# A change to a kernel

A Trainium2 kernel in raw Bass. Each change is traced through the code before it is run; then its result is given, and at the end why.

## The inputs

From the reference program:

~~~python
kernel_name = 'mk_sandwich_d1_jaxref_r8_f4ca7e'
~~~

The reference program's inputs, by name, type and shape:

~~~text
L0_attn_x: float32 [8, 512, 128]
L0_attn_w_q: float32 [16, 64, 128]
L0_attn_w_k: float32 [16, 64, 128]
L0_attn_w_v: float32 [16, 64, 128]
L0_attn_w_o: float32 [1024, 128]
L0_ffn_wqkv: float32 [2, 128, 1536]
L0_ffn_q_scale: float32 [2, 64]
L0_ffn_k_scale: float32 [2, 64]
L0_ffn_wo: float32 [2, 512, 128]
L0_ffn_ln_g: float32 [2, 128]
L0_ffn_ln_b: float32 [2, 128]
L0_ffn_w1: float32 [2, 128, 682]
L0_ffn_b1: float32 [2, 682]
L0_ffn_w2: float32 [2, 341, 128]
L0_ffn_b2: float32 [2, 128]
~~~

## The kernel

This version passes the check below. Parts that the changes do not touch are left out, as marked.

~~~python
from contextlib import ExitStack
import numpy as np
import concourse.bass as bass
from concourse import mybir
F32 = mybir.dt.float32
F32R = mybir.dt.float32r
F16 = mybir.dt.float16
BF16 = mybir.dt.bfloat16
ALU = mybir.AluOpType
ACT = mybir.ActivationFunctionType
AX = mybir.AxisListType
P = 128
BATCH, T, C = 8, 512, 128
NT = T // P
# ... lines 15 to 17 left out
LH, LD = 8, 64
LPAIRS = LH // 2
INNER = LH * LD
# ... lines 21 to 23 left out
EPS = 1e-5
MASKED = -1e30
SW = [P * (j + 1) for j in range(NT)]
SO = [sum(SW[:j]) for j in range(NT)]
SCORES = sum(SW)
# ... lines 29 to 35 stand in the diff
    def at(self, it, n):
        if isinstance(it, tuple):
            l, b = it
            return l * (BATCH * self.per + self.over) + b * self.per + (n + self.credit)
        return it * self.per + (n + self.credit)
class Steps:
    def __init__(self, eng, raised):
        self.eng, self.raised, self.n, self.it = eng, raised, 0, 0
    def start(self, it):
        self.it, self.n = it, 0
    def did(self, ins):
        ins.then_inc(self.raised.sem, 1)
        self.n += 1
    def settle(self):
        self.eng.wait_ge(self.raised.sem, self.raised.at(self.it, self.n))
    def end(self):
        assert self.n == self.raised.per, (self.n, self.raised.per)
def sandwich(nc, x, w_q, w_k, w_v, w_o, wqkv, q_scale, k_scale, wo, ln_g, ln_b, w1, b1, w2, b2,
             ident_c, causal_c, band_c, rope_cos_c, rope_sin_c, out):
    ctx = ExitStack()
    with ctx:
# ... lines 57 to 60 left out
        def sig(name, per, credit=0, over=0):
            return Signal(nc, ctx, name, per, credit, over)
        bank = [ctx.enter_context(nc.psum_tensor(f"bank{i}", [P, 512], F32)) for i in range(6)]
        wide = ctx.enter_context(nc.psum_tensor("wide", [P, 1024], F32))
        ypart = bank[3]
        x1 = sb("x1", [P, (BATCH + 1) * NT, C])
        xf = sb("xf", [P, (BATCH + 1) * NT, C])
# ... lines 68 to 80 left out
        wol = [sb(f"wol_{s}", [P, LPAIRS, C], F32R) for s in ("hi", "lo")]
# ... lines 82 to 107 left out
        xs = xh
        sq, rot_a, rot_b, qk0 = (work[:, 2 * INNER * n:2 * INNER * (n + 1)] for n in range(4))
        qk1 = sb("qk1", [P, 2 * INNER])
        qk = (qk0, qk1)
        ssq = sb("ssq", [P, 2 * LH])
# ... lines 113 to 116 left out
        vb = [v[:, :, :].rearrange("p t (a c n) -> p (t a) c n", a=2, c=LPAIRS) for v in vv]
# ... lines 118 to 123 left out
        ot = [mid[n][:, :].rearrange("p (c t) -> p c t", c=LPAIRS) for n in range(2)]
# ... lines 125 to 133 left out
        n_step = sig("n_step", 2 * NT)
        a_step = sig("a_step", 2 * NT * 2 + NT + PAIRS + 1)
        a_left = sig("a_left", NT, NT)
        xh_ready, xt_ps, xt_hi, xt_lo = sig("xh_ready", NT), sig("xt_ps", 1), sig("xt_hi", 1), sig("xt_lo", 1)
        v_ps, v_hi, v_lo = sig("v_ps", 8), sig("v_hi", 8), sig("v_lo", 8)
        z_ps, z_hi, z_lo = sig("z_ps", H), sig("z_hi", H), sig("z_lo", H)
        s_ps, s_max, s_exp = sig("scores_ps", H * NT), sig("scores_max", H * NT), sig("probs_ready", H * NT, H * NT)
        pt_ps, pt_hi, pt_lo = sig("pt_ps", 3 * H), sig("pt_hi", 3 * H), sig("pt_lo", 3 * H, 3 * H)
# ... lines 142 to 159 stand in the diff
        c_step = sig("c_step", NT * 2)
        chs, chs_dma, chn = sig("chs", 1), sig("chs_dma", 32), sig("chn", NT, NT)
        ct_ps, ct_hi, ct_lo = sig("ct_ps", 1), sig("ct_hi", 1), sig("ct_lo", 1)
        cg_ps, ca_ps, cgel, cu = sig("cg_ps", 3), sig("ca_ps", 3), sig("cgel", 3), sig("cu", 3, 3)
        cu_hi, cu_lo = sig("cu_hi", 3), sig("cu_lo", 3)
        co_ps, co_sb, co_back, cx = sig("co_ps", 1), sig("co_sb", 1), sig("co_back", 1), sig("cx", 1, 1)
        d_step, d_out = sig("d_step", 3 * NT), sig("d_out", 1)
        n_root = sig("n_var", 1), sig("n_rstd", 1)
        a_root = sig("a_var", 2), sig("a_rstd", 2)
        c_root = sig("c_var", 1), sig("c_rstd", 1)
        d_root = sig("d_var", 1), sig("d_rstd", 1)
        def hold(eng, semaphore, value):
            eng.wait_ge(semaphore, value)
            eng.sem_inc(held, 1)
# ... lines 174 to 176 left out
        def layer_norm(dve, steps, src, root, it, k, dst, last):
            for j in range(NT):
                steps.did(dve.bn_stats(stats[:, j, :], src(j)))
            hold(dve, steps.raised.sem, steps.raised.at(steps.it, steps.n))
# ... lines 181 to 183 left out
            dve.tensor_scalar(vare[:, :], mv[:, :, 1], EPS, None, ALU.add).then_inc(root[0].sem, 1)
# ... lines 185 to 195 left out
        def three(pe, acc, left, right, start=True, stop=True):
            pe.matmul(acc, left[0], right[0], start=start, stop=False)
            pe.matmul(acc, left[0], right[1], start=False, stop=False)
            return pe.matmul(acc, left[1], right[0], start=False, stop=stop)
        def cut(pair, f):
            return [f(t) for t in pair]
# ... lines 202 to 212 left out
        def _(sp):
            sp.dma_start(ident[:, :], ident_c).then_inc(s_const, 16)
            sp.dma_start(raw_q, w_q.rearrange("h d c -> d h c")).then_inc(s_weights, 16)
            sp.dma_start(raw_k, w_k.rearrange("h d c -> d h c")).then_inc(s_weights, 16)
            sp.dma_start(raw_v, w_v.rearrange("(g a) d c -> (a d) g c", a=2)).then_inc(s_weights, 16)
            sp.dma_start(raw_o, w_o.rearrange("(g p) c -> p g c", p=P)).then_inc(s_weights, 16)
            sp.dma_start(raw_causal, causal_c).then_inc(s_const, 16)
            sp.dma_start(raw_band, band_c).then_inc(s_const, 16)
            sp.dma_start(x1[:, 0:BATCH * NT, :], x.rearrange("b (j p) c -> p (b j) c", p=P)).then_inc(s_x, 16)
            sp.dma_start(rope[:, 0, :, :, :], rope_cos_c.rearrange("(j p) a d -> p j a d", p=P)).then_inc(s_const, 16)
            sp.dma_start(rope[:, 1, :, :, :], rope_sin_c.rearrange("(j p) a d -> p j a d", p=P)).then_inc(s_const, 16)
            barrier(sp, 1)
            barrier(sp, 2)
            with sp.Fori(0, DEPTH) as l:
                def layer(w, pattern="o a b -> (o a) b", **kw):
                    return w[bass.ds(l, 1)].rearrange(pattern, **kw)
                sp.dma_start(raw_qkv, layer(wqkv)).then_inc(s_lw, 16)
                sp.dma_start(raw_wo, layer(wo, "o (g p) c -> p (o g) c", p=P)).then_inc(s_lw, 16)
                sp.dma_start(raw_w1, layer(w1)).then_inc(s_lw, 16)
                for n, (r0, rows) in enumerate(HC):
                    sp.dma_start(raw_w2[0:rows, n, :], layer(w2)[r0:r0 + rows, :]).then_inc(s_lw, 16)
                for n, v in enumerate((ln_g, ln_b, b2)):
                    sp.dma_start(cols[:, n:n + 1], layer(v, "o (c k) -> (o c) k", k=1)).then_inc(s_lw, 16)
                for n in range(6):
                    r0, rows = HC[n % 3]
                    r0 += HID * (n // 3)
                    sp.dma_start(cols[0:rows, 3 + n:4 + n],
                                 layer(b1, "o (c k) -> (o c) k", k=1)[r0:r0 + rows, :]).then_inc(s_lw, 16)
                for n, v in enumerate((q_scale, k_scale)):
                    row = v[bass.ds(l, 1), :]
                    sp.dma_start(qks[:, 0, n, :], row.to_broadcast([P, LD])).then_inc(s_lw, 16)
# ... lines 244 to 249 stand in the diff
                    sp.wait_ge(chn.sem, chn.at(it, 0))
                    sp.dma_start(hs[1:P, :, C // 2:], xf[0:P - 1, bass.ds(b * NT, NT), C // 2:]).then_inc(chs_dma.sem, 16)
                    sp.dma_start(hs[0:1, 1:NT, C // 2:], xf[P - 1:P, bass.ds(b * NT, NT - 1), C // 2:]).then_inc(chs_dma.sem, 16)
                barrier(sp, l * 3 + 5)
            with sp.Fori(0, BATCH) as b:
                sp.wait_ge(d_out.sem, d_out.at(b, 1))
                sp.dma_start(out[bass.ds(b, 1)].rearrange("o (j p) c -> p (o j) c", p=P),
                             x1[:, bass.ds(b * NT, NT), :]).then_inc(s_out, 16)
            sp.wait_ge(s_out, 16 * BATCH)
        @block.gpsimd
        def _(pool):
            pool.memset(hs[0:1, 0:1, C // 2:], 0.0).then_inc(pre_pool, 1)
            pool.memset(mhalf[:, :], -0.5).then_inc(pre_pool, 1)
            pool.sem_inc(p_step.sem, p_step.credit)
            for t in (x1, xf):
                pool.memset(t[:, BATCH * NT:, :], 0.0).then_inc(pre_pool, 1)
# ... lines 266 to 272 left out
            with pool.Fori(0, DEPTH) as l:
                for t in kt:
                    z = t[:, :, :, :].bitcast(F32)
                    pool.memset(z[0:DK, :, 1, :], 0.0).then_inc(pre_pool, 1)
                    pool.memset(z[DK:P, :, 0, :], 0.0).then_inc(pre_pool, 1)
                for t in xt:
                    pool.memset(t[DK:P, 0:1].bitcast(F32), 0.0).then_inc(pre_pool, 1)
                for t in vb:
# ... lines 281 to 320 stand in the diff
                    pool.wait_ge(chn.sem, chn.at(it, 0))
                    pool.tensor_copy(hs[:, :, 0:C // 2], xf[:, bass.ds(b * NT, NT), 0:C // 2]).then_inc(chs.sem, 1)
                    inverse_root(pool, c_root, it, 0)
                    for n in range(3):
                        rows = HC[n][1]
# ... lines 326 to 329 left out
            with pool.Fori(0, BATCH) as b:
                inverse_root(pool, d_root, b, 0)
        @block.scalar
        def _(act):
# ... lines 334 to 404 left out
            def b_exp(it, j, p):
                q = j * LPAIRS + p
                act.wait_ge(bmax.sem, bmax.at(it, q + 1))
                m0 = 1 if j % NT == 0 else 0
                w = LD * (3 - m0)
                for e in range(2):
                    act.activation(lprob[:, q % 2, m0:3, e, :],
                                   bank[q % 2][:, e * w:(e + 1) * w].rearrange("p (m n) -> p m n", n=LD), ACT.Exp,
                                   bias=lneg[:, q % 4, e:e + 1],
# ... lines 414 to 426 stand in the diff
                vp = bank[4][:, :].rearrange("p (c e n) -> p c e n", c=LPAIRS, e=2)
                for r in range(2):
                    for e in range(2):
                        copy(vb[0][DK * e:DK * e + DK, 2 * (j % NT) + r, :, DK * e:DK * e + DK],
                             vp[DK * r:DK * r + DK, :, e, :]).then_inc(bv_hi.sem, 1)
            def b_qt(it, j):
                act.wait_ge(bqt_ps.sem, bqt_ps.at(it, j + 1))
                copy(qt[0][:, j % 2, :, :].rearrange("p c n -> p (c n)"), wide[:, 0:512]).then_inc(bqt_hi.sem, 1)
                for e in range(2):
                    copy(kt[0][DK * e:DK * e + DK, :, e, P * (j % NT):P * (j % NT) + P],
                         wide[DK * e:DK * e + DK, 512:1024].rearrange("p (c n) -> p c n", c=LPAIRS)).then_inc(bqt_hi.sem, 1)
            def b_ot(it, j):
                act.wait_ge(bot_ps.sem, bot_ps.at(it, j + 1))
                copy(ot[0][:, :, P * j:P * j + P], bank[5][:, :].rearrange("p (c n) -> p c n", c=LPAIRS)).then_inc(bot_hi.sem, 1)
            act.sem_inc(bexp.sem, bexp.credit)
            with act.Fori(0, DEPTH) as l:
                act.wait_ge(s_lw, (l + 1) * 16 * 21)
                copy(wl[0][:, :], raw_qkv).then_inc(lay_act, 1)
                copy(wol[0][:, :, :], raw_wo).then_inc(lay_act, 1)
# ... lines 446 to 448 left out
                copy(w1l[0][:, :], w1g[:, :]).then_inc(lay_act, 1)
                barrier(act, l * 3 + 3)
                def b_xt(it, b):
                    act.wait_ge(bxt_ps.sem, bxt_ps.at(it, b + 1))
# ... lines 453 to 484 stand in the diff
                with act.Fori(0, BATCH) as b:
                    it = l * BATCH + b
                    act.wait_ge(ct_ps.sem, ct_ps.at(it, 1))
                    copy(xt[0][:, :], bank[5][:, :]).then_inc(ct_hi.sem, 1)
                    def c_uhi(n):
                        rows = HC[n][1]
                        act.wait_ge(cu.sem, cu.at(it, n + 1))
# ... lines 492 to 504 left out
        def _(dve):
# ... lines 506 to 556 left out
            def ahead(b):
                nsteps = Steps(dve, n_step)
                nsteps.start(b)
                layer_norm(dve, nsteps, lambda j: x1[:, bass.ds(b * NT + j, 1), :].rearrange("p o c -> p (o c)"),
                           n_root, b, 0, lambda j: xh[:, j, :], xh_ready)
                nsteps.end()
            dve.sem_inc(a_left.sem, a_left.credit)
            steps = Steps(dve, a_step)
# ... lines 565 to 568 left out
            with dve.Fori(0, BATCH) as b:
# ... lines 570 to 604 left out
                hold(dve, a_back.sem, a_back.at(b, 1))
# ... lines 606 to 609 left out
                hold(dve, steps.raised.sem, steps.raised.at(steps.it, steps.n))
                layer_norm(dve, steps, tile_of(x1), a_root, b, 1, tile_of(xf), None)
                steps.settle()
                steps.end()
            barrier(dve, 2)
            half = LD // 2
            def b_rot(it, j, part):
                src = wide[:, :].rearrange("p (a h d) -> p a h d", a=2, h=LH)
                ra = rot_a[:, :].rearrange("p (a h d) -> p a h d", a=2, h=LH)
                rb = rot_b[:, :].rearrange("p (a h d) -> p a h d", a=2, h=LH)
                def table(f, lo, hi):
# ... lines 621 to 627 stand in the diff
                                      ALU.mult).then_inc(r_step.sem, 1)
# ... lines 629 to 634 stand in the diff
                dve.wait_ge(bs_ps.sem, bs_ps.at(it, q + 1))
                dve.tensor_reduce(lneg[:, q % 4, :], bank[q % 2][:, 0:2 * w].rearrange("p (e n) -> p e n", e=2),
# ... lines 637 to 643 stand in the diff
            def b_v(it, j):
                dve.wait_ge(bv_hi.sem, bv_hi.at(it, 4 * j + 4))
                vp = bank[4][:, :].rearrange("p (c e n) -> p c e n", c=LPAIRS, e=2)
                for r in range(2):
                    for e in range(2):
                        v = [t[DK * e:DK * e + DK, 2 * (j % NT) + r, :, DK * e:DK * e + DK] for t in vb]
                        low(v[1], vp[DK * r:DK * r + DK, :, e, :], v[0]).then_inc(bv_lo.sem, 1)
            def b_qt(it, j):
                dve.wait_ge(bqt_hi.sem, bqt_hi.at(it, 3 * j + 3))
                q = [t[:, j % 2, :, :].rearrange("p c n -> p (c n)") for t in qt]
                low(q[1], wide[:, 0:512], q[0]).then_inc(bqt_lo.sem, 1)
                for e in range(2):
                    k = [t[DK * e:DK * e + DK, :, e, P * (j % NT):P * (j % NT) + P] for t in kt]
                    low(k[1], wide[DK * e:DK * e + DK, 512:1024].rearrange("p (c n) -> p c n", c=LPAIRS), k[0]).then_inc(bqt_lo.sem, 1)
            def b_ot(it, j):
                dve.wait_ge(bot_hi.sem, bot_hi.at(it, j + 1))
                o = [t[:, :, P * j:P * j + P] for t in ot]
                low(o[1], bank[5][:, :].rearrange("p (c n) -> p c n", c=LPAIRS), o[0]).then_inc(bot_lo.sem, 1)
            def b_norm(it, j, steps):
                dve.wait_ge(by_ps.sem, by_ps.at(it, j + 1))
                steps.did(dve.reciprocal(linv[:, :], lsum[:, j % 2, :]))
                steps.settle()
# ... lines 666 to 672 stand in the diff
                dve.wait_ge(s_lw, (l + 1) * 16 * 21)
                dve.tensor_scalar(w1g[:, :], raw_w1, cols[:, 0:1], None, ALU.mult).then_inc(lay_dve, 1)
                n = 1
                for f in range(2):
# ... lines 677 to 679 left out
                for k, (full, pair) in enumerate(((raw_qkv, cut(wl, lambda t: t[:, :])),
                                                  (raw_wo, cut(wol, lambda t: t[:, :, :])),
                                                  (raw_w2[:, 0:2, :], cut(w2l, lambda t: t[:, 0:2, :])),
# ... lines 683 to 688 left out
                for c0, r in ((0, P), (2, HC[2][1])):
                    w = 2 if c0 == 0 else 1
                    dve.tensor_tensor(b1f[0:r, :].rearrange("p (a c) -> p a c", a=2)[:, :, c0:c0 + w],
                                      bank[0][0:r, 0:6].rearrange("p (a c) -> p a c", a=2)[:, :, c0:c0 + w],
                                      cols[0:r, 3:9].rearrange("p (a c) -> p a c", a=2)[:, :, c0:c0 + w],
                                      ALU.add).then_inc(lay_dve, 1)
                    n += 1
                assert n == 16
                barrier(dve, l * 3 + 3)
                def b_xt(it, b):
                    dve.wait_ge(bh_hi.sem, bh_hi.at(it, 2 * b + 2))
# ... lines 700 to 736 stand in the diff
                barrier(dve, l * 3 + 4)
                with dve.Fori(0, BATCH) as b:
                    it = l * BATCH + b
                    csteps.start(it)
                    here = bass.ds(b * NT, NT)
                    dve.wait_ge(chs.sem, chs.at(it, 1))
                    hold(dve, chs_dma.sem, chs_dma.at(it, 32))
                    layer_norm(dve, csteps, lambda j: hs[:, j, :], c_root, it, 0, lambda j: xh[:, j, :], chn)
# ... lines 745 to 747 left out
                    for n in range(3):
# ... lines 749 to 753 left out
                        dve.scalar_tensor_tensor(ugl[0:rows, n % 2, :], bank[2 + n % 2][0:rows, :], b1f[0:rows, n:n + 1],
                                                 gel[0:rows, n % 2, :], ALU.add, ALU.mult).then_inc(cu.sem, 1)
                    dve.wait_ge(co_back.sem, co_back.at(it, 1))
                    dve.tensor_tensor(xf[:, here, :], bank[5][:, :].rearrange("p (j c) -> p j c", j=NT),
                                      xf[:, here, :], ALU.add).then_inc(cx.sem, 1)
                barrier(dve, l * 3 + 5)
            with dve.Fori(0, BATCH) as b:
# ... lines 761 to 766 left out
                dve.tensor_tensor(x1[:, here, :], x1[:, here, :], xh[:, :, :], ALU.add).then_inc(d_out.sem, 1)
                dve.wait_ge(d_out.sem, d_out.at(b, 1))
        @block.tensor
        def _(pe):
            pe.wait_ge(s_const, 80)
            pe.wait_ge(s_weights, 64)
            for n in range(4):
                for k in range(4):
                    h = 4 * n + k
                    mm = pe.matmul(bank[n][:, P * k:P * k + P], raw_q[:, h, :], raw_k[:, h, :], start=True, stop=True)
                mm.then_inc(pre_pe, 1)
            for n in range(2):
                for k in range(4):
                    mm = pe.transpose(bank[4 + n][:, P * k:P * k + P], raw_v[:, 4 * n + k, :], ident[:, :])
# ... lines 781 to 797 left out
            def a_turn(b, h, g):
# ... lines 799 to 801 left out
                for k, (i, j) in enumerate(TG[g]):
                    mm = pe.transpose(bank[3 + n % 2][:, P * k:P * k + P],
                                      prob[:, h % 2, SO[j] + P * i:SO[j] + P * i + P], ident[:, :])
                mm.then_inc(pt_ps.sem, 1)
            def a_pv(b, h):
# ... lines 807 to 809 left out
                for j in range(NT):
                    for i in range(j + 1):
                        at = TO[(i, j)]
                        acc = wide[:, 256 * (h % 2) + DK * j:256 * (h % 2) + DK * j + DK]
                        mm = three(pe, acc, cut(pt, lambda t: t[:, h % 2, at:at + P]),
# ... lines 815 to 817 left out
            def a_yturn(b, p, first_free):
                pe.wait_ge(*first_free)
                pe.wait_ge(y_norm.sem, y_norm.at(b, p + 1))
                for j in range(NT):
                    mm = pe.transpose(bank[5][:, P * j:P * j + P],
                                      ysb[:, p % 2, j, :, :].rearrange("p e n -> p (e n)"), ident[:, :])
                mm.then_inc(yt_ps.sem, 1)
            def a_out(b, p):
                pe.wait_ge(yt_lo.sem, yt_lo.at(b, p + 1))
                mm = three(pe, wide[:, 512:1024], cut(wog, lambda t: t[:, p, :]), cut(yt, lambda t: t[:, :]),
# ... lines 828 to 830 left out
            def a_xt(b):
                pe.wait_ge(xh_ready.sem, xh_ready.at(b, NT))
                for j in range(NT):
                    mm = pe.transpose(bank[5][:, P * j:P * j + P], xh[:, j, :], ident[:, :])
                mm.then_inc(xt_ps.sem, 1)
            def a_v(b, groups):
                for g in groups:
# ... lines 838 to 842 left out
                    three(pe, bank[g % 3][:, :], cut(xt, lambda t: t[:, P * i:P * i + P]),
                          cut(wv, lambda t: t[:, n0:n0 + 512])).then_inc(v_ps.sem, 1)
# ... lines 845 to 847 left out
            with pe.Fori(0, BATCH) as b:
# ... lines 849 to 883 left out
                pe.wait_ge(z_lo.sem, z_lo.at(b + 1, 1))
                for j in range(NT):
                    mm = pe.transpose(bank[5][:, P * j:P * j + P], tail[:, P * j:P * j + P], ident[:, :])
                mm.then_inc(a_back.sem, 1)
# ... lines 888 to 894 stand in the diff
                for n in range(2):
                    mm = three(pe, wide[:, 512 * n:512 * n + 512], h, cut(wl, lambda t: t[:, 512 * n:512 * n + 512]))
                mm.then_inc(bqk_ps.sem, 1)
            def b_v(it, j):
                h = cut(xt, lambda t: t[:, P * (j % NT):P * (j % NT) + P])
                pe.wait_ge(bv_lo.sem, bv_lo.at(it, 4 * (j - 1) + 4))
                three(pe, bank[4][:, :], h, cut(wl, lambda t: t[:, 1024:1536])).then_inc(bv_ps.sem, 1)
            def b_turn(it, j):
                pe.wait_ge(bqk.sem, bqk.at(it, j + 1))
                pe.wait_ge(brot.sem, brot.at(it, j + 2))
                for n in range(8):
                    mm = pe.transpose(wide[:, P * n:P * n + P], qk[j % 2][:, P * n:P * n + P], ident[:, :])
                mm.then_inc(bqt_ps.sem, 1)
            def b_scores(it, j, p):
                q = j * LPAIRS + p
                if p == 0:
                    pe.wait_ge(bqt_lo.sem, bqt_lo.at(it, 3 * j + 3))
                pe.wait_ge(bexp.sem, bexp.at(it, 2 * q - 2))
                k0, w = (0, P) if j % NT == 0 else (P * (j % NT) - WINDOW, P + WINDOW)
                acc = bank[q % 2][:, 0:2 * w].rearrange("p (e n) -> p e n", e=2)
                three(pe, acc, cut(qt, lambda t: t[:, j % 2, p, :]), cut(kt, lambda t: t[:, p, :, k0:k0 + w]), stop=False)
# ... lines 916 to 922 stand in the diff
                    mm = pe.transpose(bank[2][:, P * m:P * m + P],
                                      lprob[:, q % 2, m, :, :].rearrange("p e n -> p (e n)"), ident[:, :])
# ... lines 925 to 938 stand in the diff
                pe.wait_ge(by_norm.sem, by_norm.at(it, j + 1))
                if j:
                    pe.wait_ge(bot_lo.sem, bot_lo.at(it, j))
                if j == 1:
                    pe.wait_ge(bh_lo.sem, bh_lo.at(it, 4))
                for n in range(LPAIRS):
                    mm = pe.transpose(bank[5][:, P * n:P * n + P], osb[:, j % 2, P * n:P * n + P], ident[:, :])
                mm.then_inc(bot_ps.sem, 1)
            with pe.Fori(0, DEPTH) as l:
                pe.wait_ge(s_lw, (l + 1) * 16 * 21)
                for n in range(6):
                    r0, rows = HC[n % 3]
                    r0 += HID * (n // 3)
                    mm = pe.matmul(bank[0][0:rows, n:n + 1], raw_w1[:, r0:r0 + rows], cols[:, 1:2], start=True, stop=True)
# ... lines 953 to 963 stand in the diff
                b_v(first, 0)
# ... lines 965 to 1004 stand in the diff
                    mm.then_inc(bo_back.sem, 1)
                barrier(pe, l * 3 + 4)
                with pe.Fori(0, BATCH) as b:
                    it = l * BATCH + b
                    pe.wait_ge(chn.sem, chn.at(it, NT))
                    pe.wait_ge(cx.sem, cx.at(it, 0))
                    for j in range(NT):
                        mm = pe.transpose(bank[5][:, P * j:P * j + P], xh[:, j, :], ident[:, :])
                    mm.then_inc(ct_ps.sem, 1)
                    pe.wait_ge(ct_lo.sem, ct_lo.at(it, 1))
                    for n in range(3):
                        r0, rows = HC[n]
                        if n == 2:
                            pe.wait_ge(cu.sem, cu.at(it, 1))
                        for a, s in ((HID, cg_ps), (0, ca_ps)):
                            acc = bank[(0 if a else 2) + n % 2][0:rows, :]
                            three(pe, acc, cut(w1l, lambda t: t[:, a + r0:a + r0 + rows]),
                                  cut(xt, lambda t: t[:, :])).then_inc(s.sem, 1)
                    for n in range(3):
                        rows = HC[n][1]
                        pe.wait_ge(cu_lo.sem, cu_lo.at(it, n + 1))
                        mm = three(pe, bank[4][:, :], cut(w2l, lambda t: t[0:rows, n, :]),
                                   cut(ut, lambda t: t[0:rows, n, :]), start=n == 0, stop=n == 2)
                    mm.then_inc(co_ps.sem, 1)
                    pe.wait_ge(co_sb.sem, co_sb.at(it, 1))
                    for j in range(NT):
                        mm = pe.transpose(bank[5][:, P * j:P * j + P], tail[:, P * j:P * j + P], ident[:, :])
                    mm.then_inc(co_back.sem, 1)
# ... lines 1033 to 1040 left out
    both = lambda a: np.concatenate([a, a], axis=-1)
# ... lines 1042 to 1067 left out
~~~

## The check

Each version is built for the chip and then run in the instruction-level simulator with its race detector on. The run must end, and the outputs must be finite and agree with the reference within bounds. A version can fail by a data race, a semaphore race, a deadlock, NaN or inf, wrong values, a read of memory that it has not written, or a refusal by the build. The simulator fills memory that was never written with NaN and refuses most reads of bytes that still belong to an earlier tile.

## Change 1, to the kernel above

~~~diff
--- before.py
+++ after.py
@@ -29,7 +29,8 @@
 TG = [[(0, 0), (0, 1), (1, 1), (0, 2)], [(1, 2), (2, 2), (0, 3), (1, 3)], [(2, 3), (3, 3)]]
 TG_NEEDS = [max(j for _, j in blks) for blks in TG]
 TO = {blk: 512 * g + P * n for g, blks in enumerate(TG) for n, blk in enumerate(blks)}
-POOL_STEPS = 9
+POOL_STEPS = 5
+AHEAD = 3
 class Signal:
     def __init__(self, nc, ctx, name, per, credit=0, over=0):
         self.sem, self.per, self.credit, self.over = ctx.enter_context(nc.semaphore(name)), per, credit, over
@@ -142,18 +143,19 @@
         y_ps, y_norm = sig("y_ps", PAIRS), sig("y_norm", PAIRS, PAIRS)
         yt_ps, yt_hi, yt_lo = sig("yt_ps", PAIRS), sig("yt_hi", PAIRS), sig("yt_lo", PAIRS)
         a_ps, a_sb, a_back = sig("a_ps", 1), sig("a_sb", 1), sig("a_back", 1)
-        r_step = sig("r_step", 2 * NT, over=4)
+        r_step = sig("r_step", 2 * NT, over=7)
         o_step = sig("o_step", NT)
-        p_step = sig("p_step", POOL_STEPS * NT, 1, over=2 * POOL_STEPS)
-        bxs, bxt_ps = sig("bxs", 1, over=1), sig("bxt_ps", 1, over=1)
+        p_step = sig("p_step", POOL_STEPS * NT, POOL_STEPS, over=4 * POOL_STEPS)
+        bxs, bxt_ps = sig("bxs", 16, over=16), sig("bxt_ps", 1, over=1)
         bh_hi, bh_lo = sig("bh_hi", 2, over=2), sig("bh_lo", 2, over=2)
-        bqk_ps, bv_ps, bsq = sig("bqk_ps", NT, over=2), sig("bv_ps", NT, over=2), sig("bsq", NT, over=2)
-        brot, bqk = sig("brot", NT, over=2), sig("bqk", NT, over=2)
-        bqt_ps, bqt_hi = sig("bqt_ps", NT, over=1), sig("bqt_hi", 3 * NT, over=3)
-        bqt_lo = sig("bqt_lo", 3 * NT, over=3)
-        bv_hi, bv_lo = sig("bv_hi", 4 * NT, over=8), sig("bv_lo", 4 * NT, 4, over=8)
-        bs_ps, bmax, bexp = sig("bs_ps", 16, over=1), sig("bmax", 16, over=1), sig("bexp", 32, 4, over=2)
-        bpt_ps, bpt_hi, bpt_lo = sig("bpt_ps", 16), sig("bpt_hi", 16), sig("bpt_lo", 16, 1)
+        bqk_ps, bv_ps, bsq = sig("bqk_ps", NT, over=4), sig("bv_ps", NT, over=3), sig("bsq", NT, over=4)
+        bssq = sig("bssq", NT, 1, over=3)
+        brot, bqk = sig("brot", NT, over=3), sig("bqk", NT, over=4)
+        bqt_ps, bqt_hi = sig("bqt_ps", NT, over=2), sig("bqt_hi", 3 * NT, over=6)
+        bqt_lo = sig("bqt_lo", 3 * NT, over=6)
+        bv_hi, bv_lo = sig("bv_hi", 4 * NT, over=12), sig("bv_lo", 4 * NT, 4, over=12)
+        bs_ps, bmax, bexp = sig("bs_ps", 16, over=4), sig("bmax", 16, over=4), sig("bexp", 32, 4, over=8)
+        bpt_ps, bpt_hi, bpt_lo = sig("bpt_ps", 16, over=3), sig("bpt_hi", 16, over=3), sig("bpt_lo", 16, 1, over=3)
         by_ps, by_norm = sig("by_ps", NT), sig("by_norm", NT, NT)
         bot_ps, bot_hi, bot_lo = sig("bot_ps", NT), sig("bot_hi", NT), sig("bot_lo", NT)
         bo_ps, bo_sb, bo_back, bx = sig("bo_ps", 1), sig("bo_sb", 1), sig("bo_back", 1), sig("bx", 1, 1)
@@ -244,6 +246,10 @@
                     sp.dma_start(qks[:, 1, n, 0:LD // 2], row[:, LD // 2:].to_broadcast([P, LD // 2])).then_inc(s_lw, 16)
                     sp.dma_start(qks[:, 1, n, LD // 2:], row[:, 0:LD // 2].to_broadcast([P, LD // 2])).then_inc(s_lw, 16)
                 barrier(sp, l * 3 + 3)
+                sp.dma_start(xs[:, :, :], xf[:, 0:NT, :]).then_inc(bxs.sem, 16)
+                with sp.Fori(0, BATCH) as b:
+                    sp.wait_ge(bxt_ps.sem, bxt_ps.at((l, b), 1))
+                    sp.dma_start(xs[:, :, :], xf[:, bass.ds(b * NT + NT, NT), :]).then_inc(bxs.sem, 16)
                 barrier(sp, l * 3 + 4)
                 with sp.Fori(0, BATCH) as b:
                     it = l * BATCH + b
@@ -281,40 +287,32 @@
                     pool.memset(t[0:DK, :, :, DK:P], 0.0).then_inc(pre_pool, 1)
                     pool.memset(t[DK:P, :, :, 0:DK], 0.0).then_inc(pre_pool, 1)
                 barrier(pool, l * 3 + 3)
-                def ahead(b):
-                    pool.tensor_copy(xs[:, :, :], xf[:, bass.ds(b * NT, NT), :]).then_inc(bxs.sem, 1)
                 def turn_qk(it, j):
                     steps = Steps(pool, p_step)
                     steps.start(it)
                     steps.n = POOL_STEPS * j
                     pool.wait_ge(bsq.sem, bsq.at(it, j + 1))
-                    w = LD // 2
                     squares = sq.rearrange("p (h d) -> p h d", d=LD)
-                    while w:
-                        dst = squares[:, :, 0:w] if w > 1 else ssq[:, :, None]
-                        steps.did(pool.tensor_tensor(dst, squares[:, :, 0:w], squares[:, :, w:2 * w], ALU.add))
-                        if w > 1:
+                    for w in (LD // 2, LD // 4):
+                        steps.did(pool.tensor_tensor(squares[:, :, 0:w], squares[:, :, 0:w], squares[:, :, w:2 * w], ALU.add))
+                        if w == LD // 2:
                             steps.settle()
-                        else:
-                            hold(pool, steps.raised.sem, steps.raised.at(steps.it, steps.n))
-                        w //= 2
+                    pool.wait_ge(brot.sem, brot.at(it, j + 1))
+                    steps.did(pool.tensor_tensor(qk[j % 2][:, :], rot_a[:, :], rot_b[:, :], ALU.add))
+                    hold(pool, bssq.sem, bssq.at(it, j + 1))
                     steps.did(pool.tensor_scalar(ssqc[:, :], ssq[:, :], 1e-24, None, ALU.max))
                     steps.settle()
                     steps.did(pool.tensor_tensor(rnorm[:, :], ssqc[:, :], mhalf[:, :], ALU.pow))
-                    pool.wait_ge(brot.sem, brot.at(it, j + 1))
-                    steps.did(pool.tensor_tensor(qk[j % 2][:, :], rot_a[:, :], rot_b[:, :], ALU.add))
                     steps.settle()
                     assert steps.n == POOL_STEPS * (j + 1)
                     v = qk[j % 2][:, :].rearrange("p (h d) -> p h d", d=LD)
                     pool.tensor_tensor(v, v, rnorm[:, :, None].to_broadcast([P, 2 * LH, LD]),
                                        ALU.mult).then_inc(bqk.sem, 1)
-                ahead(0)
-                for j in range(2):
+                for j in range(4):
                     turn_qk((l, 0), j)
                 with pool.Fori(0, BATCH) as b:
-                    ahead(b + 1)
-                    for j in range(NT):
-                        turn_qk((l, b), j + 2)
+                    for j in range(4, 4 + NT):
+                        turn_qk((l, b), j)
                 barrier(pool, l * 3 + 4)
                 with pool.Fori(0, BATCH) as b:
                     it = l * BATCH + b
@@ -414,13 +412,13 @@
                                    accum_out=lsum[:, j % 2, 2 * p + e:2 * p + e + 1]).then_inc(bexp.sem, 1)
             def b_pt(it, j, p):
                 q = j * LPAIRS + p
-                m0 = 1 if j == 0 else 0
+                m0 = 1 if j % NT == 0 else 0
                 act.wait_ge(bpt_ps.sem, bpt_ps.at(it, q + 1))
                 copy(lpt[0][:, q % 2, m0:3, :].rearrange("p m n -> p (m n)"),
                      bank[2][:, m0 * P:3 * P]).then_inc(bpt_hi.sem, 1)
             def b_sq(it, j):
                 act.wait_ge(bqk_ps.sem, bqk_ps.at(it, j + 1))
-                act.wait_ge(p_step.sem, p_step.at(it, POOL_STEPS * j))
+                act.wait_ge(bssq.sem, bssq.at(it, j))
                 act.activation(sq[:, :], wide[:, :], ACT.Square).then_inc(bsq.sem, 1)
             def b_v(it, j):
                 act.wait_ge(bv_ps.sem, bv_ps.at(it, j + 1))
@@ -453,32 +451,35 @@
                     copy(xt[0][0:DK, :], bank[5][0:DK, :]).then_inc(bh_hi.sem, 1)
                     copy(xt[0][DK:P, 1:T], bank[5][DK:P, 0:T - 1]).then_inc(bh_hi.sem, 1)
                 first = (l, 0)
+                def slot(it, j, p):
+                    b_pt(it, j, p)
+                    b_exp(it, *divmod(j * LPAIRS + p + 1, LPAIRS))
+                    if p == 0:
+                        b_v(it, j + 2)
+                    if p == 1:
+                        if j == NT:
+                            b_ot(it, NT - 1)
+                        b_qt(it, j + 1)
+                        if j == 1:
+                            b_xt(it, 1)
+                    if p == 2:
+                        if 1 <= j < NT:
+                            b_ot(it, j - 1)
+                        b_sq(it, j + 3)
                 b_xt(first, 0)
                 b_sq(first, 0)
                 b_v(first, 0)
                 b_sq(first, 1)
                 b_v(first, 1)
                 b_qt(first, 0)
+                b_sq(first, 2)
                 b_exp(first, 0, 0)
+                for n in range(AHEAD):
+                    slot(first, *divmod(n, LPAIRS))
                 with act.Fori(0, BATCH) as b:
                     it = (l, b)
-                    for j in range(NT):
-                        b_pt(it, j, 0)
-                        b_exp(it, j, 1)
-                        b_sq(it, j + 2)
-                        b_pt(it, j, 1)
-                        b_exp(it, j, 2)
-                        if j:
-                            b_ot(it, j - 1)
-                        b_v(it, j + 2)
-                        b_pt(it, j, 2)
-                        b_exp(it, j, 3)
-                        b_qt(it, j + 1)
-                        if j == 1:
-                            b_xt(it, 1)
-                        b_pt(it, j, 3)
-                        b_exp(it, j + 1, 0)
-                    b_ot(it, NT - 1)
+                    for n in range(AHEAD, AHEAD + NT * LPAIRS):
+                        slot(it, *divmod(n, LPAIRS))
                     act.wait_ge(bo_ps.sem, bo_ps.at(it, 1))
                     copy(tail[:, :], bank[5][:, :]).then_inc(bo_sb.sem, 1)
                 barrier(act, l * 3 + 4)
@@ -621,7 +622,7 @@
                     return ropes[:, f, j % NT, :, None, lo:hi].to_broadcast([P, 2, LH, hi - lo])
                 if part == 0:
                     dve.wait_ge(bsq.sem, bsq.at(it, j + 1))
-                    dve.wait_ge(p_step.sem, p_step.at(it, POOL_STEPS * j))
+                    dve.wait_ge(p_step.sem, p_step.at(it, POOL_STEPS * j - 2))
                     dve.tensor_tensor(ra, src, table(0, 0, LD), ALU.mult).then_inc(r_step.sem, 1)
                 else:
                     dve.tensor_tensor(rb[:, :, :, 0:half], src[:, :, :, half:LD], table(1, 0, half),
@@ -629,6 +630,10 @@
                     dve.wait_ge(r_step.sem, r_step.at(it, 2 * j + 2))
                     dve.tensor_tensor(rb[:, :, :, half:LD], src[:, :, :, 0:half], table(1, half, LD),
                                       ALU.mult).then_inc(brot.sem, 1)
+            def b_ssq(it, j):
+                dve.wait_ge(p_step.sem, p_step.at(it, POOL_STEPS * j + 2))
+                squares = sq.rearrange("p (h d) -> p h d", d=LD)
+                dve.tensor_reduce(ssq[:, :], squares[:, :, 0:LD // 4], AX.X, ALU.add).then_inc(bssq.sem, 1)
             def b_max(it, j, p):
                 q = j * LPAIRS + p
                 w = P if j % NT == 0 else P + WINDOW
@@ -637,7 +642,7 @@
                                   AX.X, ALU.max, negate=True).then_inc(bmax.sem, 1)
             def b_pt(it, j, p):
                 q = j * LPAIRS + p
-                m0 = 1 if j == 0 else 0
+                m0 = 1 if j % NT == 0 else 0
                 dve.wait_ge(bpt_hi.sem, bpt_hi.at(it, q + 1))
                 v = [t[:, q % 2, m0:3, :].rearrange("p m n -> p (m n)") for t in lpt]
                 low(v[1], bank[2][:, m0 * P:3 * P], v[0]).then_inc(bpt_lo.sem, 1)
@@ -666,7 +671,7 @@
                 dve.tensor_tensor(osb[:, j % 2, :].rearrange("p (h d) -> p h d", d=LD),
                                   ypart[:, :].rearrange("p (h d) -> p h d", d=LD),
                                   linv[:, :, None].to_broadcast([P, LH, LD]), ALU.mult).then_inc(by_norm.sem, 1)
-            for s in (bv_lo, bpt_lo, by_norm, bx, chn, cu, cx):
+            for s in (bssq, bv_lo, bpt_lo, by_norm, bx, chn, cu, cx):
                 dve.sem_inc(s.sem, s.credit)
             bsteps, csteps, dsteps = Steps(dve, o_step), Steps(dve, c_step), Steps(dve, d_step)
             with dve.Fori(0, DEPTH) as l:
@@ -700,37 +705,45 @@
                     low(xt[1][0:DK, :], bank[5][0:DK, :], xt[0][0:DK, :]).then_inc(bh_lo.sem, 1)
                     low(xt[1][DK:P, 1:T], bank[5][DK:P, 0:T - 1], xt[0][DK:P, 1:T]).then_inc(bh_lo.sem, 1)
                 first = (l, 0)
+                def slot(it, j, p):
+                    b_max(it, *divmod(j * LPAIRS + p + 1, LPAIRS))
+                    b_pt(it, j, p)
+                    if p == 0:
+                        if j:
+                            b_norm(it, j - 1, bsteps)
+                        b_ssq(it, j + 2)
+                        b_v(it, j + 2)
+                    if p == 1:
+                        if j == NT:
+                            b_ot(it, NT - 1)
+                        b_qt(it, j + 1)
+                        if j == 1:
+                            b_xt(it, 1)
+                    if p == 2:
+                        if 1 <= j < NT:
+                            b_ot(it, j - 1)
+                        b_rot(it, j + 3, 0)
+                    if p == 3:
+                        b_rot(it, j + 3, 1)
                 b_xt(first, 0)
                 for j in range(2):
                     b_rot(first, j, 0)
                     b_rot(first, j, 1)
                     b_v(first, j)
+                    b_ssq(first, j)
                 b_qt(first, 0)
+                b_rot(first, 2, 0)
+                b_rot(first, 2, 1)
                 b_max(first, 0, 0)
+                for n in range(AHEAD):
+                    slot(first, *divmod(n, LPAIRS))
                 with dve.Fori(0, BATCH) as b:
                     it = (l, b)
                     bsteps.start(it)
                     here = bass.ds(b * NT, NT)
-                    for j in range(NT):
-                        b_max(it, j, 1)
-                        b_pt(it, j, 0)
-                        b_rot(it, j + 2, 0)
-                        b_max(it, j, 2)
-                        b_pt(it, j, 1)
-                        if j:
-                            b_ot(it, j - 1)
-                        b_rot(it, j + 2, 1)
-                        b_max(it, j, 3)
-                        b_pt(it, j, 2)
-                        b_v(it, j + 2)
-                        b_qt(it, j + 1)
-                        if j == 1:
-                            b_xt(it, 1)
-                        b_pt(it, j, 3)
-                        b_max(it, j + 1, 0)
-                        b_norm(it, j, bsteps)
+                    for n in range(AHEAD, AHEAD + NT * LPAIRS):
+                        slot(it, *divmod(n, LPAIRS))
                     bsteps.end()
-                    b_ot(it, NT - 1)
                     dve.wait_ge(bo_back.sem, bo_back.at(it, 1))
                     dve.tensor_tensor(xf[:, here, :], bank[5][:, :].rearrange("p (j c) -> p j c", j=NT),
                                       xf[:, here, :], ALU.add).then_inc(bx.sem, 1)
@@ -888,7 +901,7 @@
             barrier(pe, 2)
             def b_qk(it, j):
                 h = cut(xt, lambda t: t[:, P * (j % NT):P * (j % NT) + P])
-                if isinstance(it[1], int) and j == 1:
+                if j == 1:
                     pe.wait_ge(brot.sem, brot.at(it, 1))
                 elif j >= 2:
                     pe.wait_ge(bqt_lo.sem, bqt_lo.at(it, 3 * (j - 1)))
@@ -916,7 +929,7 @@
                 pe.matmul(acc, ident16[:, :], band[:, :, P + WINDOW - w:], start=False, stop=True).then_inc(bs_ps.sem, 1)
             def b_pt(it, j, p):
                 q = j * LPAIRS + p
-                m0 = 1 if j == 0 else 0
+                m0 = 1 if j % NT == 0 else 0
                 pe.wait_ge(bexp.sem, bexp.at(it, 2 * q + 2))
                 pe.wait_ge(bpt_lo.sem, bpt_lo.at(it, q))
                 for m in range(m0, 3):
@@ -925,14 +938,14 @@
                 mm.then_inc(bpt_ps.sem, 1)
             def b_pv(it, j, p):
                 q = j * LPAIRS + p
-                m0 = 1 if j == 0 else 0
+                m0 = 1 if j % NT == 0 else 0
                 pe.wait_ge(bpt_lo.sem, bpt_lo.at(it, q + 1))
                 pe.wait_ge(bv_lo.sem, bv_lo.at(it, 4 * j + 4))
                 if p == 0:
                     pe.wait_ge(by_norm.sem, by_norm.at(it, j))
                 for m in range(m0, 3):
                     mm = three(pe, ypart[:, P * p:P * p + P], cut(lpt, lambda t: t[:, q % 2, m, :]),
-                               cut(vb, lambda t: t[:, 2 * j - 1 + m, p, :]), start=m == m0, stop=m == 2)
+                               cut(vb, lambda t: t[:, 2 * (j % NT) - 1 + m, p, :]), start=m == m0, stop=m == 2)
                 if p == LPAIRS - 1:
                     mm.then_inc(by_ps.sem, 1)
             def b_ot(it, j):
@@ -953,11 +966,40 @@
                 mm.then_inc(lay_pe, 1)
                 barrier(pe, l * 3 + 3)
                 def b_xt(it, b):
-                    pe.wait_ge(bxs.sem, bxs.at(it, b + 1))
+                    hold(pe, bxs.sem, bxs.at(it, 16 * b + 16))
                     for j in range(NT):
                         mm = pe.transpose(bank[5][:, P * j:P * j + P], xs[:, j, :], ident[:, :])
                     mm.then_inc(bxt_ps.sem, 1)
                 first = (l, 0)
+                def slot(it, j, p):
+                    b_scores(it, *divmod(j * LPAIRS + p + 1, LPAIRS))
+                    b_pt(it, j, p)
+                    if p == 0:
+                        if j:
+                            b_pv(it, j - 1, LPAIRS - 1)
+                        if j == 1:
+                            pe.wait_ge(bx.sem, bx.at(it, 0))
+                            b_xt(it, 1)
+                        b_v(it, j + 2)
+                        b_turn(it, j + 1)
+                    if p == 1:
+                        if j >= 2:
+                            b_ot(it, j - 1)
+                        b_pv(it, j, 0)
+                    if p == 2:
+                        if j == NT:
+                            pe.wait_ge(bot_lo.sem, bot_lo.at(it, NT))
+                            for n in range(LPAIRS):
+                                mm = three(pe, bank[5][:, :], cut(wol, lambda t: t[:, n, :]), cut(ot, lambda t: t[:, n, :]),
+                                           start=n == 0, stop=n == LPAIRS - 1)
+                            mm.then_inc(bo_ps.sem, 1)
+                        if j == 1:
+                            b_ot(it, 0)
+                            pe.wait_ge(bh_lo.sem, bh_lo.at(it, 4))
+                        b_pv(it, j, 1)
+                        b_qk(it, j + 3)
+                    if p == 3:
+                        b_pv(it, j, 2)
                 b_xt(first, 0)
                 pe.wait_ge(bh_lo.sem, bh_lo.at(first, 2))
                 b_qk(first, 0)
@@ -965,40 +1007,14 @@
                 b_qk(first, 1)
                 b_v(first, 1)
                 b_turn(first, 0)
+                b_qk(first, 2)
                 b_scores(first, 0, 0)
+                for n in range(AHEAD):
+                    slot(first, *divmod(n, LPAIRS))
                 with pe.Fori(0, BATCH) as b:
                     it = (l, b)
-                    for j in range(NT):
-                        b_pt(it, j, 0)
-                        b_scores(it, j, 1)
-                        if j == 2:
-                            pe.wait_ge(bh_lo.sem, bh_lo.at(it, 4))
-                        b_qk(it, j + 2)
-                        b_pt(it, j, 1)
-                        b_scores(it, j, 2)
-                        b_pv(it, j, 0)
-                        if j:
-                            if j == 1:
-                                pe.wait_ge(bx.sem, bx.at((l, b), 0))
-                            b_ot(it, j - 1)
-                        b_v(it, j + 2)
-                        b_pt(it, j, 2)
-                        b_scores(it, j, 3)
-                        b_pv(it, j, 1)
-                        b_turn(it, j + 1)
-                        if j == 1:
-                            pe.wait_ge(bot_lo.sem, bot_lo.at(it, 1))
-                            b_xt(it, 1)
-                        b_pt(it, j, 3)
-                        b_pv(it, j, 2)
-                        b_scores(it, j + 1, 0)
-                        b_pv(it, j, 3)
-                    b_ot(it, NT - 1)
-                    pe.wait_ge(bot_lo.sem, bot_lo.at(it, NT))
-                    for n in range(LPAIRS):
-                        mm = three(pe, bank[5][:, :], cut(wol, lambda t: t[:, n, :]), cut(ot, lambda t: t[:, n, :]),
-                                   start=n == 0, stop=n == LPAIRS - 1)
-                    mm.then_inc(bo_ps.sem, 1)
+                    for n in range(AHEAD, AHEAD + NT * LPAIRS):
+                        slot(it, *divmod(n, LPAIRS))
                     pe.wait_ge(bo_sb.sem, bo_sb.at(it, 1))
                     for j in range(NT):
                         mm = pe.transpose(bank[5][:, P * j:P * j + P], tail[:, P * j:P * j + P], ident[:, :])
~~~

### Trace

**Step 1, the hunks in order.**
- Constants: `POOL_STEPS` goes 9 to 5, and `AHEAD = 3` is new.
- Signals: `over` and `per` change for `r_step`, `p_step`, `bxs` and the b-phase semaphores. `bssq` is new (per 4, credit 1, over 3).
- SP: DMAs `xf` to `xs` (which is `xh`), one before and one per batch of a loop, signalling `bxs`.
- Pool: `ahead` is removed, folding stops after two adds, and turns become 4 ahead plus `j` 4..7 per batch.
- ACT: `b_pt` uses `j % NT`, `b_sq` waits on `bssq`, and the schedule moves into `slot`.
- DVE: `b_rot` waits `p_step` at `5j - 2`, `b_ssq` is new and reduces `sq` into `ssq`, and a `slot` schedule is used.
- PE: the `b_qk` wait, `j % NT` in `b_pt`/`b_pv`, `b_xt` waits on DMA counts, and a `slot` schedule reorders bank 5 users.

**Step 2, the `xs` DMAs.** Could two DMAs share `bxs` in flight? SP waits `bxt_ps.at((l, b), 1)`, which is 9l+b+1. PE raises it only after `hold(pe, bxs.sem, bxs.at(it, 16 * b + 16))`. Only one DMA is outstanding, so a full multiple of 16 means landed data, as the Trainium skill's DMA page requires. Per layer there are 1+8 DMAs, 144 counts, equal to 8·16+16. The last DMA (b=7) reads blocks 32..35, the pad that Pool cleared. PE waits for it before `barrier(pe, l * 3 + 4)`, so the C phase use of `xh` is clear of it. The DMA of block b+1 also finishes before DVE adds into that block.

**Step 3, the `sq` and `ssq` chain.** Pool's first fold is settled before the second. DVE reads after `p_step` 5j+2. ACT overwrites `sq` for j only after `bssq.at(it, j)`, which is the reduction of j-1. DVE writes `ssq` for j after Pool step 5j+2, by which time `ssqc` of j-1 was settled. The fold leaves 16 columns, and DVE reduces `0:LD // 4`, so the sum is complete. `rot_a` is rewritten after 5(j-1)+3, the qk add of j-1. These close.

**Step 4, `wide` under the new order.** `b_qk(2)` waits `bqt_lo` 3, the low copies of turn 0. `b_turn(1)` waits `brot` 3, so rotation 2 has finished reading `wide`. A middle trip: `b_qk(5)` waits 12, which is qt 0..3; then turn 4 waits `brot` 6, rotation 5. These hold. `qk[j % 2]` is rewritten by Pool after `brot` j+1, which implies `b_qk(j)` and thus turn j-2 evacuated. That closes too.

**Step 5, `xt` reuse.** ACT writes `xt[0]` for the next batch in slot (1,1). Its slot (1,0) already ran `b_v(it, 3)`, waiting `bv_ps` 4, so PE's last read of the old `xt` is over; `b_qk(3)` came earlier in slot (0,2). PE then waits `bh_lo` 4 before `b_qk(it, 4)`. The `xt` tile is guarded.

**Step 6, bank 5 in the new order.** In slot (1,0) PE waits `bx` and runs `b_xt(it, 1)`, four transposes into `bank[5]`. ACT reads `bank[5]` in its slot (1,1), after `b_pt(1,1)`, `b_exp(1,2)` and the three copies of `b_qt(2)`. DVE reads it later still, after `bh_hi`. The next PE writer is slot (1,2):

`if j == 1: b_ot(it, 0)` and only then `pe.wait_ge(bh_lo.sem, bh_lo.at(it, 4))`.

Is anything inside `b_ot(it, 0)` enough? It waits `by_norm.at(it, 1)`. The line `if j:` skips `bot_lo`, and `if j == 1:` skips `bh_lo`, because here j is 0. `by_norm` 1 is raised by DVE in slot (1,0), before its `b_xt`.

**Step 7, can an earlier PE wait cover it?** PE's waits in slots (1,1) and (1,2) up to that point, b = 0:
- - Slot (1,1): `b_scores(1,2)` needs `bexp` 10; `b_pt(1,1)` needs `bexp` 12 and `bpt_lo` 5; `b_pv(1,0)` needs `bpt_lo` 5, `bv_lo` 8 and again `by_norm` 1.
- Slot (1,2): `b_scores(1,3)` needs `bexp` 12; `b_pt(1,2)` needs `bexp` 14 and `bpt_lo` 6.

`bexp` 14 is ACT's `b_exp(1,2)`, issued before `b_qt(2)` and `b_xt`. `bpt_lo` 6 is DVE's `b_pt(1,1)`, also before `b_qt(2)` and `b_xt`. None of these orders the four `bank[5]` reads (two ACT, two DVE) before PE's transposes of `osb`. ACT still has three copies to do before its first read, so PE is likely to write over the transposed input. The former order had `b_ot(it, 0)` first and a `bot_lo` 1 wait before `b_xt`; that wait was removed. The PSUM page of the Trainium skill says engines sharing a bank and quadrant need a semaphore between them, so this is a race and a bank conflict.

**Step 8, the counts over a whole layer.** `p_step` has 4+32 = 36 turns of 5, matching 160+20. `bsq` has 36. `brot` comes from DVE: 0, 1, 2 ahead, no p==3 in n=0..2, then four per batch, 35 in all. Pool's last turn (b=7, j=7) waits `brot.at((l, 7), 8)` = 35l+36, but only 35l+35 exist. `bssq` is likewise one short: 35l+37 wanted, 35l+36 there. DVE's next increments lie past the C phase, where it waits `chs` from Pool. So Pool hangs at the end of the layer's b phase. This is certain, but met eight batches later than step 6.

**Step 9, remaining places.** `(j % NT)` for `vb` at j=4 skips m=0, so the index starts at 0 and stays in bounds. `b_v(4)` in slot (2,0) overwrites `vb` block 0; it waits on earlier `bv_lo` only for the bank, while the readers `b_pv(1,·)` precede it on PE, whose `bv_ps` gates ACT. `b_ot(NT - 1)` and `bo_ps` are chained through `bot_lo`.

**Step 10, weighing.** Two faults stand. The unordered write of `bank[5]` by `b_ot(it, 0)` against the `b_xt` reads occurs in layer 0, batch 0, slot (1,2). The missing 36th rotation hangs Pool only at the end of batch 7. The forecast is that the race detector reports the bank 5 conflict first, with the hang as the alternative.

Verdict before the run: it fails with a data race (chance of passing: 3 in 100).

### Result

The version failed with a data race.

~~~text
PsumBankConflict: PSUM bank conflict (core 0): PE WRITE(bank5) and the earlier Activation READ(bank5) both use PSUM bank 5, partitions 0-31, and nothing orders them: the earlier instruction is Activation instruction #1245 and engine PE is only synchronized with Activation instructions through #1241.
Prior Instruction I-1452 : ACT Activation wait:S[bxt_ps]>=R[Activation_tmp_1449] out=[dt.float32r@xt_hi_set:[[512, 64], [1, 512]]] in=[dt.float32@bank5_set:[[512, 64], [1, 512]], 0, 1, 0] func=ActivationFunctionType.Copy  update:S[bh_hi]++1
Current Instruction I-5329 :  PE Matmult wait:S[by_norm]>=R[PE_tmp_5302] out=[dt.float32@bank5_set:[[512, 128], [1, 128]]] in=[dt.float32@ident_set:[[128, 128], [1, 128]], dt.float32@ysb_set:[[1024, 128], [1, 128]]] start_tensor_calc=True stop_tensor_calc=True is_transpose=True tile_size=(128, 128) tile_position=(0, 0) 
~~~

## Trying a fix

Steps 6 and 7 found this: the Activation read is `b_xt`'s `bank5` copy, #1245; PE, synchronized through #1241, starts `b_ot(it, 0)` behind `by_norm` alone. The `bh_lo` wait must precede it. Step 8's hang is mended too: Pool drops the unused 36th turn, with its `over` counts.

~~~diff
--- before.py
+++ after.py
@@ -146,10 +146,10 @@
         r_step = sig("r_step", 2 * NT, over=7)
         o_step = sig("o_step", NT)
-        p_step = sig("p_step", POOL_STEPS * NT, POOL_STEPS, over=4 * POOL_STEPS)
+        p_step = sig("p_step", POOL_STEPS * NT, POOL_STEPS, over=3 * POOL_STEPS)
         bxs, bxt_ps = sig("bxs", 16, over=16), sig("bxt_ps", 1, over=1)
         bh_hi, bh_lo = sig("bh_hi", 2, over=2), sig("bh_lo", 2, over=2)
         bqk_ps, bv_ps, bsq = sig("bqk_ps", NT, over=4), sig("bv_ps", NT, over=3), sig("bsq", NT, over=4)
         bssq = sig("bssq", NT, 1, over=3)
-        brot, bqk = sig("brot", NT, over=3), sig("bqk", NT, over=4)
+        brot, bqk = sig("brot", NT, over=3), sig("bqk", NT, over=3)
         bqt_ps, bqt_hi = sig("bqt_ps", NT, over=2), sig("bqt_hi", 3 * NT, over=6)
         bqt_lo = sig("bqt_lo", 3 * NT, over=6)
@@ -309,8 +309,8 @@
                     pool.tensor_tensor(v, v, rnorm[:, :, None].to_broadcast([P, 2 * LH, LD]),
                                        ALU.mult).then_inc(bqk.sem, 1)
-                for j in range(4):
+                for j in range(3):
                     turn_qk((l, 0), j)
                 with pool.Fori(0, BATCH) as b:
-                    for j in range(4, 4 + NT):
+                    for j in range(3, 3 + NT):
                         turn_qk((l, b), j)
                 barrier(pool, l * 3 + 4)
@@ -995,6 +995,6 @@
                             mm.then_inc(bo_ps.sem, 1)
                         if j == 1:
+                            pe.wait_ge(bh_lo.sem, bh_lo.at(it, 4))
                             b_ot(it, 0)
-                            pe.wait_ge(bh_lo.sem, bh_lo.at(it, 4))
                         b_pv(it, j, 1)
                         b_qk(it, j + 3)
~~~

`bh_lo` 4 follows both copies and both low parts of `b_xt`, and none of them needs `b_ot(it, 0)`, so no cycle arises. Pool then runs 35 turns, matching 35 `brot` and `bssq`; PE needs `bqk` only to 6 per batch and `b_rot(it, 7, 0)` needs `p_step` 33 of 35. The unfinished seventh rotation crossing the barrier, and left-out lines, are the remaining risk. Chance of passing: 77 in 100.

The patched version passed the check.

The run confirms the patched version as a whole and was not made on a chip. The wait cures the `bank[5]` fault and costs no valid overlap: `b_ot(it, 0)` overwrites what it guards. Pool keeps its order and drops only the unused turn; no run tested those hunks alone. "Seventh rotation" means index 7, the layer's 36th. Inside `b_ot`, the `if j == 1:` wait on `bh_lo` is now redundant.

## Why change 1 failed

The deciding rule is the PSUM page's: two engines on one bank and quadrant need a semaphore between them. Before the change `b_ot(it, 0)` ran first, `bot_lo` 1 was awaited before `b_xt`, and the bank's next writer, `b_ot(it, 1)`, waited `bh_lo` 4 itself. A chip would be exposed too: by that page an overlap raises `PSUM_COLLISION`, and an early write replaces data still to be read. Not run.

The trace in hindsight. Steps 6 and 7 decided it, and they hold. Step 8 is false in one count, "eight batches later than step 6": from b = 0 to b = 7 is seven.

Its hang stands by recount, not by a run: `brot` gets 3+32 = 35 per layer while Pool's last turn wants 35l+36, and `bssq` reaches 35l+36 with its credit against 35l+37. The patched version cannot meet it, since its 35 turns per layer match. The failing run settles only the `bank[5]` doubt. No deciding step rested on left-out lines.

To carry over. When a reordered schedule puts a new writer of a shared PSUM bank after a producer, check that the write is ordered after every read of what that producer wrote, and that the wait which gives this order stands before the write rather than on the line after it.
